# A change to a kernel

A Trainium2 kernel in raw Bass. Each change is traced through the code before it is run; then its result is given, and at the end why.

## The inputs

From the reference program:

~~~python
kernel_name = 'mk_recurrent_d2_jaxref_r8_03f8a8'
~~~

The reference program's inputs, by name, type and shape:

~~~text
L0_attn_x: float32 [8, 512, 128]
L0_attn_Wz: float32 [128, 128]
L0_attn_bz: float32 [128]
L0_attn_Wx: float32 [128, 128]
L0_attn_bx: float32 [128]
L0_attn_WB: float32 [128, 16]
L0_attn_bB: float32 [16]
L0_attn_WC: float32 [128, 16]
L0_attn_bC: float32 [16]
L0_attn_Wdt: float32 [128, 128]
L0_attn_bdt: float32 [128]
L0_attn_A_log: float32 [128, 16]
L0_attn_Wout: float32 [128, 128]
L0_attn_bout: float32 [128]
L0_ffn_router_w: float32 [8, 128]
L0_ffn_w1_w: float32 [8, 512, 128]
L0_ffn_w1_b: float32 [8, 512]
L0_ffn_w2_w: float32 [8, 128, 512]
L0_ffn_w2_b: float32 [8, 128]
L0_ffn_wg_w: float32 [8, 512, 128]
L0_ffn_wg_b: float32 [8, 512]
L1_attn_WQ: float32 [128, 128]
L1_attn_WK: float32 [128, 128]
L1_attn_WV: float32 [128, 128]
L1_ffn_w_ln1: float32 [128]
L1_ffn_Wq: float32 [128, 1024]
L1_ffn_Wkva: float32 [128, 48]
L1_ffn_Wkvb: float32 [16, 512]
L1_ffn_Wo: float32 [1024, 128]
L1_ffn_w_ln2: float32 [128]
L1_ffn_Wgate: float32 [128, 8]
L1_ffn_expert_bias: float32 [8]
L1_ffn_Wg: float32 [8, 128, 64]
L1_ffn_Wu: float32 [8, 128, 64]
L1_ffn_Wd: float32 [8, 64, 128]
L1_ffn_sWg: float32 [1, 128, 64]
L1_ffn_sWu: float32 [1, 128, 64]
L1_ffn_sWd: float32 [1, 64, 128]
~~~

## The kernel

This version passes the check below. Parts that the changes do not touch are left out, as marked.

~~~python
from contextlib import ExitStack
import numpy as np
import concourse.bass as bass
from concourse import mybir
ACT = mybir.ActivationFunctionType
ALU = mybir.AluOpType
AX = mybir.AxisListType
BF16 = mybir.dt.bfloat16
F32 = mybir.dt.float32
F32R = mybir.dt.float32r
I32 = mybir.dt.int32
U32 = mybir.dt.uint32
B, L, D, N = 8, 512, 128, 16
TB = L // 128
NT = B * TB
E0, F0 = 8, 512
TILE = 256
NTILE = 2 * B * L // TILE + E0 - 1
CLUMP = 3
KA, KB, KC = 400.0, 420.0, 440.0
FC = F0 // 128
H, DH, R, ROPE, NOPE = 16, 64, 16, 32, 32
E1, I1 = 8, 64
EPS = 1e-5
THETA = 100000.0
BIG = 1e30
TABLES = {ACT.Exp: ("exp",), ACT.Tanh: ("exp", "gelu"), ACT.Gelu: ("gelu",), ACT.Ln: ("ln",)}
SWITCH = 40.0
LAG = {"pe": 197.0, "dve": 130.0, "act": 152.0, "pool": 70.0, "sp": 2500.0}
TO = {"pe": 80.0, "dve": 0.0, "act": 0.0, "pool": 25.0, "sp": 0.0}
class Step:
    func = None
    def __init__(self, lane, emit, after, ns, key, sem, inc, lag):
        self.lane, self.emit, self.ns, self.key = lane, emit, ns, key
        self.after = [a for a in after if a is not None]
        self.sem, self.inc, self.lag, self.value = sem, inc, lag, None
class Queues:
    def __init__(self, sems):
        self.sems, self.steps, self.key = sems, [], 0.0
    def add(self, lane, emit, after=(), ns=100.0, sem=None, lag=None):
        lag = lag or LAG[lane]
        s = Step(lane, emit, after, ns, (self.key, len(self.steps)), sem or self.sems[lane], 16 if sem else 1, lag)
        self.steps.append(s)
        return s
# ... lines 45 to 59 left out
        for _ in self.steps:
# ... lines 61 to 84 left out
    def emit(self, lane, eng):
        seen = {}
        for s in self.queue[lane]:
            need = {}
            for a in s.after:
                k = a.sem.name
                if a.value > seen.get(k, 0) and a.value > need.get(k, (0, None))[0]:
                    need[k] = (a.value, a.sem)
            for k, (value, sem) in need.items():
                eng.wait_ge(sem, value)
                seen[k] = value
            s.emit(eng).then_inc(s.sem, s.inc)
class Place:
    def __init__(self, nc):
        self.nc, self.at = nc, -(-nc.sbuf_base // 64) * 64
    def tensor(self, name, shape, dt=F32):
        size = 2 if dt == BF16 else 4
        for n in shape[1:]:
            size *= n
        t = self.nc.alloc_sbuf_tensor_at("t_" + name, list(shape), dt, offset=self.at)
        self.at += -(-size // 32) * 32
        assert self.at <= self.nc.sbuf_usable_end, (name, self.at)
        return t
class Ring:
    def __init__(self, bufs, after=()):
        self.bufs, self.i, self.last = list(bufs), 0, [tuple(after)] * len(bufs)
    def take(self):
        k = self.i % len(self.bufs)
        self.i += 1
        free = self.last[k]
        assert free is not None, "taken before it was handed back"
        self.last[k] = None
        return self.bufs[k], list(free), k
    def give(self, k, *steps):
        assert self.last[k] is None
        self.last[k] = steps
def host_constants():
    p = np.arange(128)
    ident = np.eye(128, dtype=np.float32)
# ... lines 124 to 130 left out
    mask = np.zeros((128, L), np.float32)
# ... lines 132 to 138 left out
    keys[0:32], keys[64:96] = np.tile(cos, (2, 1)), np.tile(sin, (2, 1))
    cos, sin = np.repeat(cos, 8, 0), np.repeat(sin, 8, 0)
    first = np.tile(8.0 - np.arange(8, dtype=np.float32), (128, 1))
    keep = np.ones((128, 8, NT), np.float32)
    keep[:, :, 0] = 0
    start = np.tile(TILE * np.arange(NTILE, dtype=np.float32), (128, 1))
# ... lines 145 to 147 left out
    cat = lambda *a: np.ascontiguousarray(np.concatenate([x.reshape(128, -1) for x in a], 1), np.float32)
# ... lines 149 to 153 left out
    }
def col(width):
    out, at = {}, 0
    for name, n in width:
        out[name] = (at, at + n)
        at += n
    return out, at
CP, CP_N = col([("ident", 128), ("first", 8)])
CA, CA_N = col([("gather", 128), ("keep", 8 * NT), ("start", NTILE), ("spread", 1024)])
CQ, CQ_N = col([("cos", L), ("sin", L), ("keys", L), ("half", 512)])
CB, CB_N = col([("tri", 128), ("mask", L)])
WA, WA_N = col([("z", 128), ("x", 128), ("dt", 128), ("B", 128), ("C", 128), ("router", 8)])
WQ, WQ_N = col([("rope", 512), ("key", 128)])
WM, WM_N = col([("g", 640), ("u", 640), ("gate", 8), ("v", 128)])
BV, BV_N = col([("z", 1), ("x", 1), ("B", 1), ("C", 1), ("dt", 1), ("A", 16), ("ln1", 1), ("ln2", 1)])
WF, WF_N = col([("out", 128), ("bout", 128)])
WG, WG_N = col([("qT", 128), ("kT", 128), ("down", 640), ("ebias", 8)])
GN = F0 + FC
UN = 2 * F0 + FC + D
def host_layout(x):
    g = lambda n: np.asarray(x[n])
    cat = lambda *a: np.ascontiguousarray(np.concatenate([t.reshape(128, -1) for t in a], 1))
    zero = lambda *s: np.zeros(s, np.float32)
    wB, wC = g("L0_attn_WB"), g("L0_attn_WC")
    out = {"x": np.ascontiguousarray(g("L0_attn_x"))}
    out["wa"] = cat(g("L0_attn_Wz"), g("L0_attn_Wx"), g("L0_attn_Wdt"), np.tile(wB, (1, 8)), np.tile(wC, (1, 8)),
                    g("L0_ffn_router_w").T)
    rep = lambda v: np.tile(v, 8).reshape(128, 1)
    out["bv"] = cat(g("L0_attn_bz"), g("L0_attn_bx"), rep(g("L0_attn_bB")), rep(g("L0_attn_bC")), g("L0_attn_bdt"),
                    g("L0_attn_A_log").reshape(16, 128).T, g("L1_ffn_w_ln1"), g("L1_ffn_w_ln2"))
    gu = lambda w, s: cat(w.transpose(1, 0, 2), s[0], zero(128, 64))
    down = zero(5, 128, 128)
    down[:4] = g("L1_ffn_Wd").reshape(4, 128, 128)
    down[4, :64] = g("L1_ffn_sWd")[0]
    row = lambda v: np.tile(v.reshape(1, -1), (128, 1))
    out["wf"] = cat(g("L0_attn_Wout"), row(g("L0_attn_bout")))
    out["wg"] = cat(g("L1_attn_WQ").T, g("L1_attn_WK").T, down.transpose(1, 0, 2), row(g("L1_ffn_expert_bias")))
    wq = g("L1_ffn_Wq").reshape(128, H, DH)
# ... lines 192 to 198 left out
    kvb = g("L1_ffn_Wkvb").reshape(R, H, NOPE).transpose(1, 2, 0)
    blocks = zero(4, 4, NOPE, 4, R)
    for h in range(4):
        blocks[:, h, :, h, :] = kvb.reshape(4, 4, NOPE, R)[:, h]
    out["wn"] = cat(rows(wqn), rows(blocks), rows(g("L1_ffn_Wo").reshape(H, DH, 128)[:, :NOPE]))
    out["wm"] = cat(gu(g("L1_ffn_Wg"), g("L1_ffn_sWg")), gu(g("L1_ffn_Wu"), g("L1_ffn_sWu")), g("L1_ffn_Wgate"), g("L1_attn_WV"))
    fold = lambda b: b.reshape(E0, FC, 128).transpose(0, 2, 1)
    out["weg"] = np.ascontiguousarray(np.concatenate([g("L0_ffn_wg_w").transpose(0, 2, 1), fold(g("L0_ffn_wg_b"))], 2))
    out["weu"] = np.ascontiguousarray(np.concatenate([
# ... lines 208 to 211 left out
def recurrent_moe_block(nc, a, dbg=None):
    ctx = ExitStack()
    place = Place(nc)
    sb = place.tensor
    sem = lambda name: ctx.enter_context(nc.semaphore(name))
    q = Queues({lane: sem("s_" + lane) for lane in ("sp", "pe", "act", "dve", "pool")})
    def cols(ap):
        n = 1
        for s in ap.shape[1:]:
            n *= s
        return n
    def act(out, in_, func, after=(), bias=None, scale=1.0):
        ns = 0.833 * cols(in_) + 90 + 90 * ((bias is not None) + (not isinstance(scale, float)))
        kw = {} if bias is None else {"bias": bias}
        s = q.add("act", lambda e: e.activation(out, in_, func, scale=scale, **kw), after, ns)
        s.func = func
        return s
    def tt(lane, out, x, y, op, after=()):
        ns = (cols(out) + 66) / 0.96 if lane == "dve" else 2.1 * cols(out) + 150
        return q.add(lane, lambda e: e.tensor_tensor(out, x, y, op), after, ns)
    def ts(lane, out, x, s1, s2, op0, op1=None, after=(), half=True):
        c = cols(out)
        ns = (c * (0.5 if half else 1) + 66 + 60 * (not isinstance(s1, float)) + 60 * isinstance(s2, bass.AP)) / 0.96 if lane == "dve" else 0.9 * c + 150
        kw = {} if op1 is None else {"op1": op1}
        return q.add(lane, lambda e: e.tensor_scalar(out, x, s1, s2, op0=op0, **kw), after, ns)
    def stt(out, x, s, y, op0, op1, after=()):
        return q.add("dve", lambda e: e.scalar_tensor_tensor(out, x, s, y, op0, op1), after, (cols(out) + 80) / 0.96)
    def copy(out, x, after=(), half=False):
        return q.add("dve", lambda e: e.tensor_copy(out, x), after, (cols(out) * (0.5 if half else 1) + 66) / 0.96)
    def reduce(out, x, op, after=()):
        return q.add("dve", lambda e: e.tensor_reduce(out, x, AX.X, op), after, (cols(x) + 66) / 0.96)
    def dma(out, in_, slot, after=(), ns=None, lag=2500.0):
        raw = lambda x: x.bitcast(F32) if x.dtype == F32R else x
        return q.add("sp", lambda e: e.dma_start(raw(out), raw(in_)), after, ns or 60.0, sem=slot, lag=lag)
    def memset(lane, ap, v, after=()):
        return q.add(lane, lambda e: e.memset(ap, v), after, 60 + cols(ap) * 0.8)
    def mm(parts, after=()):
        ns = 0.0
        for o, w, x, _, _ in parts:
            n = cols(x)
            if w.dtype == F32:
                ns += max(4 * n * 0.4167, 110) / (4 if w.shape[1] <= 32 and len(parts) % 4 == 0 else 1)
            elif w.dtype == F32R:
                ns += max(n * 0.4167, 105)
            else:
                ns += max(n * 0.4167, 58)
        def emit(e):
            for o, w, x, start, stop in parts:
                i = e.matmul(o, w, x, start=start, stop=stop, skip_group_check=True)
            return i
        return q.add("pe", emit, after, ns)
    def transposes(parts, after=()):
        def emit(e):
            for o, x, i in parts:
                r = e.transpose(o, x, i)
            return r
        return q.add("pe", emit, after, 110.0 * len(parts))
    def f(t):
        return t.bitcast(F32)
    def split(hi, lo, src, after, lo_lane="pool", hi_lane="act", lo_after=()):
        h = act(hi, src, ACT.Copy, after) if hi_lane == "act" else copy(hi, src, after)
        l = tt(lo_lane, lo, src, f(hi), ALU.subtract, [h, *lo_after])
        return h, l
    def three(out, w, x):
        (wh, wl), (xh, xl) = w, x
        return [(out, wh, xh), (out, wh, xl), (out, wl, xh)]
    def group(parts):
        n = len(parts)
        return [(o, w, x, i == 0, i == n - 1) for i, (o, w, x) in enumerate(parts)]
    X = sb("X", [128, NT, D])
    XN = sb("XN", [128, NT, D])
# ... lines 283 to 293 left out
    gate = [sb(f"gate{i}", [128, NT]) for i in range(2)]
# ... lines 295 to 336 left out
    place.at = region_w
    wq_h, wq_l = sb("wq_h", [128, WQ_N], F32R), sb("wq_l", [128, WQ_N], F32R)
    wl_h, wl_l = sb("wl_h", [128, H * R], F32R), sb("wl_l", [128, H * R], F32R)
    wm_h, wm_l = sb("wm_h", [128, WM_N], F32R), sb("wm_l", [128, WM_N], F32R)
    m1_h, m1_l = sb("m1_h", [128, 128], F32R), sb("m1_l", [128, 128], F32R)
    down = sb("down", [128, 5, 128])
    wvo = sb("wvo", [128, 2, 128])
    cq = sb("cq", [128, 3 * L])
# ... lines 345 to 347 left out
    raw_w = sb("raw_w", [128, WM_N])
# ... lines 349 to 386 left out
    ident = cp[:, CP["ident"][0]:CP["ident"][1]]
# ... lines 388 to 414 left out
    W = lambda name: (wa_h[:, WA[name][0]:WA[name][1]], wa_l[:, WA[name][0]:WA[name][1]])
    ps = [ctx.enter_context(nc.psum_tensor(f"ps{i}", [128, 512], F32)) for i in range(8)]
    misc = Ring([ps[0]])
# ... lines 418 to 422 left out
    Xs = nc.dram_tensor("sorted_x", (NTILE * TILE, D), F32, kind="Internal").ap()
    Ys = nc.dram_tensor("sorted_y", (NTILE * TILE, D), F32, kind="Internal").ap()
# ... lines 425 to 430 left out
    def layer_norm(b, dst, after, extra_after=()):
        st, free, k = stat.take()
        T = slice(TB * b, TB * (b + 1))
# ... lines 434 to 446 left out
        return out
    def transpose_split(src, b, after):
        p, pf, pk = misc.take()
        t = transposes([(p[:, 128 * i:128 * (i + 1)], src[:, TB * b + i, :], ident) for i in range(TB)], [*after, *pf, in_cp])
        (h, l), xf, xk = xnT.take()
        hi = act(h[:, :], p[:, :], ACT.Copy, [t, *xf])
        lo = tt("dve", l[:, :], p[:, :], f(h[:, :]), ALU.subtract, [hi, *xf])
        misc.give(pk, lo)
        return (h, l), [hi, lo], xk
    def project(w, x, after):
        p, pf, pk = misc.take()
        m = mm(group(three(p[:, :], w, (x[0][:, :], x[1][:, :]))), [*after, *pf])
        return p, m, pk
# ... lines 460 to 472 left out
        p, m, pk = project(W("dt"), x, after)
        x_last.append(m)
        t1, f1, k1 = tmp.take()
# ... lines 476 to 485 left out
        p, m, pk = project(W("x"), x, after)
# ... lines 487 to 501 left out
        p, m, pk = project(W("B"), x, after)
# ... lines 503 to 505 left out
        p, m, pk = project(W("C"), x, after)
# ... lines 507 to 510 left out
        p, m, pk = project(W("z"), x, after)
# ... lines 512 to 557 left out
        p, pf, pk = misc.take()
# ... lines 559 to 570 left out
        nd = layer_norm(b, XN, [in_x[b // 4]])
        xn_done.append(nd)
        p, pf, pk = r_ga.take()
        t = transposes([(p[:, 128 * i:128 * (i + 1)], XN[:, TB * b + i, :], ident) for i in range(TB)], [*nd, *pf, in_cp])
        x, xf, xk = tmp.take()
        e = act(x[:, :], p[:, :], ACT.Copy, [t, *xf])
        r_ga.give(pk, e)
        p, pf, pk = r_ga.take()
# ... lines 579 to 583 left out
    def front(b):
        q.key = 33.0 * (b - 1) - 10
        x, xs, xk = transpose_split(XN, b, xn_done[b])
        xl, fronts[b] = ssm_front(b, x, [*xs, *wa_done])
        xnT.give(xk, *xl)
    def pick(lg, oh1, oh2, m1, m2, t, r, first, after, n, t2):
        bc = lambda v: v.unsqueeze(2).to_broadcast([128, n, 8])
        fb = first.unsqueeze(1).to_broadcast([128, n, 8])
        x = lg
        w = list(after)
        out = []
        for oh, m in ((oh1, m1), (oh2, m2)):
            a1 = reduce(m, x, ALU.max, w)
            a2 = tt("dve", t, x, bc(m), ALU.is_equal, [a1])
            a3 = tt("dve", t, t, fb, ALU.mult, [a2])
            a4 = reduce(r, t, ALU.max, [a3])
            a5 = tt("dve", oh, t, bc(r), ALU.is_equal, [a4])
            out += [a1, a5]
            if oh is oh1:
                x = t2
                w = [stt(x, oh, -BIG, lg, ALU.mult, ALU.add, [a5]), a5]
        return out
# ... lines 606 to 617 left out
        p, pf, pk = r_eo.take()
        tri = cb[:, CB["tri"][0]:CB["tri"][1]]
        m = mm([(p[:, 0:256], tri, hot[:, :], True, True), (p[:, 256:512], ones_b[:, :], hot[:, :], True, True)], [h, cb_done, c_ones, *pf])
        k1 = copy(tot[:, :].rearrange("p (e t) -> p e t", t=NT), p[:, 256:512].rearrange("p (t e) -> p e t", e=8), [m])
# ... lines 622 to 652 left out
    xt_ring, xT_ring, ge_ring, hd_ring, yt_ring = Ring(xt_b), Ring(xT_b), Ring(ge_b, [cb_done]), Ring(hd_b), Ring(yt_b)
    def expert_weights(dst, src, slot, i, after):
        def load(e):
            r = e.value_load(texp_i[0:1, i:i + 1], min_val=0, max_val=E0 - 1)
            return e.dma_start(dst[:, :], src[bass.ds(r, 1), :, :].rearrange("e p n -> p (e n)"))
        return q.add("sp", load, after, 300.0, sem=slot, lag=4000.0)
    def moe_in(i, scattered, table):
        (k, wg), wf_, wr = wg_ring.take()
        lw = expert_weights(wg, a["weg"], s_wg[k], i, [table, *wf_])
        (xk_, xt), xf, xr = xt_ring.take()
        lx = dma(xt[:, :, :], Xs[TILE * i:TILE * (i + 1), :].rearrange("(j p) d -> p j d", p=128), s_xt[xk_], [*scattered, *xf])
        p, pf, pk = r_eo.take()
# ... lines 665 to 695 left out
        p, pf, pk = r_eo.take()
        parts = []
# ... lines 698 to 711 left out
        def out(i):
            q.key = 66.0 + 6.0 * i
            written.append(moe_out(i, tiles[i], table))
# ... lines 715 to 729 left out
    def combine(b, written, slots, gates, s_done):
        (k, gt), gf, gk = gt_ring.take()
        mo, mf, mk = mo_ring.take()
        th, hf, hk = th_ring.take()
# ... lines 734 to 746 left out
        T = slice(TB * b, TB * (b + 1))
# ... lines 748 to 783 left out
    in_wm = dma(raw_w[:, :], a["wm"], sem("s_b0"), over)
# ... lines 785 to 787 left out
    in_cq = dma(cq[:, :], a["cq"][:, :3 * L], sem("s_b4"), over)
    in_hf = dma(raw_h[:, :], a["cq"][:, 3 * L:], sem("s_b5"), over)
    mask = cb[:, CB["mask"][0]:CB["mask"][1]]
    q.key = 399.0
    n_gu = WM["v"][0]
    w1_ = ts("dve", raw_w[:, :n_gu], raw_w[:, :n_gu], BVc("ln2"), None, ALU.mult, after=[in_wm])
    wm_done = split(wm_h[:, :], wm_l[:, :], raw_w[:, :], [w1_], lo_lane="dve")
    w2_ = ts("dve", raw_q[:, :512], raw_q[:, :512], BVc("ln1"), 0.125, ALU.mult, ALU.mult, after=[in_wq])
    w3_ = ts("dve", raw_q[:, 512:], raw_q[:, 512:], BVc("ln1"), None, ALU.mult, after=[in_wq])
    k0 = 512
    w4_ = ts("dve", raw_q[:, k0 + 64:k0 + 80], raw_q[:, k0 + 64:k0 + 80], -1.0, None, ALU.mult, after=[w3_])
    wq_done = split(wq_h[:, :], wq_l[:, :], raw_q[:, :], [w2_, w3_, w4_], lo_lane="dve")
    p, pf, pk = misc.take()
    m = mm([(p[:, 64 * g:64 * (g + 1)], raw_n[:, 128 * g:128 * (g + 1)], raw_n[:, 512 + 64 * g:512 + 64 * (g + 1)], True, True) for g in range(4)], [in_wn, *pf])
    w5_ = ts("dve", raw_n[:, 0:256].rearrange("p (j r h) -> p j h r", j=2, r=R), p[:, 0:256].rearrange("p (j h r) -> p j h r", j=2, r=R), BVc("ln1"), 0.125, ALU.mult, ALU.mult, after=[m], half=False)
    wl_done = split(wl_h[:, :], wl_l[:, :], raw_n[:, 0:256], [w5_], lo_lane="dve")
    misc.give(pk, w5_)
    p, pf, pk = misc.take()
    m = mm([(p[64 * (g % 2):64 * (g % 2 + 1), 128 * (g // 2):128 * (g // 2 + 1)], raw_n[:, 512 + 64 * g:512 + 64 * (g + 1)],
             raw_n[:, 768 + 128 * g:768 + 128 * (g + 1)], True, True) for g in range(4)], [in_wn, *pf])
    wvo_done = copy(wvo[:, :, :], p[:, 0:256].rearrange("p (j c) -> p j c", j=2), [m])
    misc.give(pk, wvo_done)
    G = lambda name: raw_g[:, WG[name][0]:WG[name][1]]
    p, pf, pk = misc.take()
    m = mm([(p[:, 0:128], G("qT"), G("kT"), True, True)], [in_wg, *pf])
    w6_ = ts("dve", raw_g[:, 0:128], p[:, 0:128], float(D) ** -0.5, None, ALU.mult, after=[m], half=False)
    m1_done = split(m1_h[:, :], m1_l[:, :], raw_g[:, 0:128], [w6_], lo_lane="dve")
    misc.give(pk, w6_)
    dn_done = ts("dve", down[:, :, :], G("down").rearrange("p (i c) -> p i c", i=5), 0.5, None, ALU.mult, after=[in_wg])
    eb_done = copy(ebias[:, :], G("ebias"), [in_wg])
    hf_done = copy(half[:, :], raw_h[0:16, :], [in_hf])
    prep = [*wm_done, *wq_done, *wl_done, wvo_done, *m1_done, dn_done, eb_done, hf_done, in_cq]
    every = [*moe_done, *prep]
    o2_done = memset("dve", f(ones2[:, :]), 1.0, every)
    kone, vone = [], []
# ... lines 823 to 826 left out
    R_ = lambda bufs: Ring(bufs, every)
    yT, pk_r, rt_r, qg_r = R_(yT_b), R_(pk_b), R_(rt_b), R_(list(enumerate(qg_b)))
    K_r, v_r, pt_r, qm_r = R_(list(enumerate(zip(KH_b, KL_b)))), R_(list(zip(v1_b, vl_b))), R_(pt_b), R_(qm_b)
    nm_r, row_r, ysb_r, yn_r, yf_r = R_(list(enumerate(nm_b))), R_(list(enumerate(row_b))), R_(ysb_b), R_(yn_b), R_(yf_b)
    s1_r, hm_r, cT_r, wk_r, rc_r, rt8_r, ch_r = R_(s1_b), R_(hm_b), R_(cT_b), rt_r, R_(rc_b), R_(rt8_b), R_(ch_b)
    qg_r.last[2] = (*every, *x1_done)
    misc = Ring(ps[0:3], every)
# ... lines 834 to 837 left out
    s_K = [[sem(f"s_K{i}{j}") for j in range(4)] for i in range(2)]
    s_nm = [sem(f"s_nm{i}") for i in range(3)]
    s_row = [sem(f"s_row{i}") for i in range(2)]
    def tsplit(src, b, after):
        p, pf, pk = misc.take()
        t = transposes([(p[:, 128 * i:128 * (i + 1)], src[:, i, :], ident) for i in range(TB)], [*after, *pf, in_cp])
        (h, l), xf, xk = yT.take()
        hi = act(h[:, :], p[:, :], ACT.Copy, [t, *xf])
        lo = tt("dve", l[:, :], p[:, :], f(h[:, :]), ALU.subtract, [hi, *xf])
        misc.give(pk, lo)
        return (h, l), [hi, lo], xk, t
    def proj(w, x, after):
        p, pf, pk = misc.take()
        m = mm(group(three(p[:, :], w, (x[0][:, :], x[1][:, :]))), [*after, *pf])
        return p, m, pk
    def head_part(b, st):
        T = slice(TB * b, TB * (b + 1))
        base = [x1_done[b], *prep, *xn_done[b]]
        nd = layer_norm(b, XN, base)
        st["xn"] = nd
        sc = wkr[:, TB * b:TB * (b + 1)]
        a1 = tt("dve", sc, rstd[:, T], rstd[:, T], ALU.mult, [*nd])
        a2 = tt("dve", sc, sc, mv[:, T, 1], ALU.mult, [a1])
        a3 = ts("dve", sc, sc, EPS, None, ALU.add, after=[a2])
        a4 = q.add("pool", lambda e: e.tensor_tensor(sc, sc, mhalf, ALU.pow), [a3, c_mh], 1000)
        xr, rf, rk = rt_r.take()
        xr = xr[:, :].rearrange("p (t d) -> p t d", t=TB)
        rs = [ts("dve", xr[:, t, :], XN[:, TB * b + t, :], wkr[:, TB * b + t:TB * b + t + 1], None, ALU.mult, after=[a4, nd[t], *rf]) for t in range(TB)]
        x, xs, xk, st["xt"] = tsplit(XN[:, T, :], b, nd)
        st["rs"] = rs
        yield
        p, m, pk = proj((m1_h[:, :], m1_l[:, :]), x, [*xs, *m1_done])
        st["qmm"] = m
        (qh, ql), qf, qk = qm_r.take()
        e1 = act(qh[:, :], p[:, :], ACT.Copy, [m, *qf])
        e2 = tt("dve", ql[:, :], p[:, :], f(qh[:, :]), ALU.subtract, [e1, *qf])
        misc.give(pk, e2)
        st["qm"] = (qh, ql, [e1, e2], qk)
        yield
        (v1, vl), vf, vk = v_r.take()
        p, pf, pk = misc.take()
        vh_, vl_ = wm_h[:, WM["v"][0]:WM["v"][1]], wm_l[:, WM["v"][0]:WM["v"][1]]
        parts = []
        for t in range(TB):
            sl = slice(128 * t, 128 * (t + 1))
            parts += group([(p[:, sl], x[0][:, sl], vh_), (p[:, sl], x[0][:, sl], vl_), (p[:, sl], x[1][:, sl], vh_)])
        m = st["vm"] = mm(parts, [*xs, *wm_done, *pf])
        ev = act(v1[:, :, 0:128], p[:, :].rearrange("p (t d) -> p t d", t=TB), ACT.Copy, [m, *vf, *vone])
        misc.give(pk, ev)
        st["x"] = (x, xs, xk)
        yield
        xr_x, rs_, rk_, tr = tsplit(xr[:, :, :], b, rs)
        rt_r.give(rk, tr)
        st["xr"] = (xr_x, rs_, rk_)
        yield
        p, m, pk = proj((wq_h[:, 512:640], wq_l[:, 512:640]), xr_x, [*rs_, *wq_done])
        st["qlast"] = [m]
        (kh, kf, kk), (kl, kf2, kk2) = pk_r.take(), pk_r.take()
        t1, f1, k1 = rt_r.take()
# ... lines 897 to 900 left out
        b3 = tt("dve", t1[0:32, :], t1[0:32, :], t2[0:32, :], ALU.add, [b1, b2])
        b4 = copy(t1[32:64, :], p[32:64, :], [m, *f1])
        misc.give(pk, b1, b2, b4)
        b5 = act(kh[0:64, :], t1[0:64, :], ACT.Copy, [b3, b4, *kf])
        b6 = tt("dve", kl[0:64, :], t1[0:64, :], f(kh[0:64, :]), ALU.subtract, [b5, *kf2])
        rt_r.give(k1, b6)
        rt_r.give(k2, b3)
        (ki, (KH, KL)), Kf, Kk = K_r.take()
        kd = []
        for j, (dst, src, dep) in enumerate(((KH, kh, b5), (KL, kl, b6))):
            for o in range(2):
                kd.append(dma(dst[48 * o:48 * (o + 1), :], src[0:48, :], s_K[ki][2 * j + o], [dep, *Kf]))
        pk_r.give(kk, *kd[0:2], b6)
        pk_r.give(kk2, *kd[2:4])
        st["K"] = (KH, KL, [*kd, *kone], Kk)
        yield
        p, pf, pk = misc.take()
        lh, ll = wq_h[:, 512 + 32:512 + 48], wq_l[:, 512 + 32:512 + 48]
        parts = []
        for t in range(TB):
            o, sl = p[:, 16 * t:16 * (t + 1)], slice(128 * t, 128 * (t + 1))
            parts += group([(o, xr_x[0][:, sl], lh), (o, xr_x[0][:, sl], ll), (o, xr_x[1][:, sl], lh)])
        m = mm(parts, [*rs_, *wq_done, *pf])
        st["qlast"].append(m)
        el = copy(vl[:, :, 0:16], p[:, 0:64].rearrange("p (t d) -> p t d", t=TB), [m, *vf, *vone])
        misc.give(pk, el)
        st["v"] = (v1, vl, ev, el, vk)
        yield
    def query_pair(b, st, j):
        x, xs, xk = st["xr"]
# ... lines 931 to 933 left out
        (t1, f1, k1), (t2, f2, k2), (t3, f3, k3), (t4, f4, k4) = (rt_r.take() for _ in range(4))
        a1 = tt("dve", t1[:, :], pE[:, :], c, ALU.mult, [mE, *f1])
        a2 = tt("dve", t2[:, :], pO[:, :], s_, ALU.mult, [mO, *f2])
        a3 = tt("dve", t3[:, :], pE[:, :], s_, ALU.mult, [mE, *f3])
# ... lines 938 to 943 left out
        for src, dep in ((t1, a5), (t3, a6)):
# ... lines 945 to 951 left out
        p, m, pk = proj((wl_h[:, 128 * j:128 * (j + 1)], wl_l[:, 128 * j:128 * (j + 1)]), x, [*xs, *wl_done])
# ... lines 953 to 958 left out
        (gi, qg), gf, gk = qg_r.take()
        ds = []
        for i, (ph, pl, kh, kl, (dh, dl)) in enumerate(packs):
            for n, (src, dep, k) in enumerate(((ph, dh, kh), (pl, dl, kl))):
# ... lines 963 to 965 left out
                ds.append(d)
        Qs[2 * b + j] = dict(qg=qg, loaded=ds, k=gk, free=gf, used=[], rows=[], norms=[])
        yield
    def max_bank(parts, out, w, after):
        p, pf, pk = sm_r.take()
        m = mm([(p[:, w * i:w * (i + 1)], x, y, True, True) for i, (x, y) in enumerate(parts)], [*after, *pf])
        rs = [q.add("dve", lambda e, i=i: e.tensor_tensor_reduce(p[:, w * i:w * (i + 1)], p[:, w * i:w * (i + 1)], mask[:, L - w:L], -1.0, BIG, ALU.add, ALU.min, out[i]),
                    [m, cb_done], (w + 74) / 0.96) for i in range(len(parts))]
        sm_r.give(pk, *rs)
        return m, rs
    def causal_cut(t, heads, after):
        return q.add("pool", lambda e: e.affine_select(t, t, [[0, heads], [1, 128]] if heads > 1 else [[1, 128]], ALU.is_ge, 0.0, base=0, channel_multiplier=-1), after, 130 + 0.9 * 128 * heads)
    def maxima(b, st, Q, g4):
        KH, KL, kd, _ = st["K"]
        qg = Q["qg"]
        (ni, (nmx, nmt)), nf, nk = nm_r.take()
        rs = []
        need = [*Q["loaded"], *kd, *nf]
        for qb in range(TB):
            per = (4, 2, 1, 1)[qb]
            w = 128 * (qb + 1)
            for h0 in range(0, 4, per):
                hs = range(h0, h0 + per)
                m, r = max_bank([(qg[0:96, 4 * g4 + h, 128 * qb:128 * (qb + 1)], KH[0:96, 0:w]) for h in hs], [nmx[:, TB * h + qb:TB * h + qb + 1] for h in hs], w, need)
                rs += r
                Q["used"].append(m)
            yield
        c = finish_max(rs, nmx, nmt, 4)
        d = dma(qg[96:97, 4 * g4:4 * g4 + 4, :], nmt[:, :], s_nm[ni], [c, *Q["free"]])
        nm_r.give(nk, d)
        Q["rows"].append(d)
        yield
    def finish_max(rs, nmx, nmt, heads):
        n = TB * heads
        p, pf, pk = misc.take()
        t = transposes([(p[0:n, 0:128], nmx[:, 0:n], ident)], [*rs, *pf])
        c = act(nmt[0:n, :], p[0:n, 0:128], ACT.Copy, [t])
        misc.give(pk, c)
        return c
    def attend(b, st, Q, g4, rows):
        KH, KL, kd, _ = st["K"]
        qg = Q["qg"]
        v1, vl, ev, el, _ = st["v"]
# ... lines 1009 to 1036 left out
        p, pf, pk = misc.take()
# ... lines 1038 to 1041 left out
        yn, yfree, _ = st["yn"]
# ... lines 1043 to 1051 left out
    def latents_back(b, st, j, norms):
        yn, _, yk = st["yn"]
        p, pf, pk = misc.take()
        t = transposes([(p[:, 128 * i:128 * (i + 1)], yn[:, i, :], ident) for i in range(TB)], [*norms, *pf])
        yn_r.give(yk, t)
        if j == 0:
            st["yf"] = yf_r.take()
        yf, ff, _ = st["yf"]
        c = act(yf[:, j, :], p[:, :], ACT.Copy, [t, *ff])
        misc.give(pk, c)
        st.setdefault("yfd", []).append(c)
    def single(b, st):
        x, xs, xk = st["x"]
        qh, ql, qd, qk = st["qm"]
        v1, vl, ev, el, vk = st["v"]
        (ni, (nmx, nmt)), nf, nk = nm_r.take()
        need = [*xs, *qd, *nf]
        rs, used = [], []
        for qb in range(TB):
            w = 128 * (qb + 1)
            qs = slice(128 * qb, 128 * (qb + 1))
            m, r = max_bank([(qh[:, qs], x[0][:, 0:w])], [nmx[:, qb:qb + 1]], w, need)
            rs += r
            used.append(m)
        c = finish_max(rs, nmx, nmt, 1)
        (ri, row), rf, rk = row_r.take()
        d = dma(row[:, :], nmt[0:TB, :], s_row[ri], [c, *rf])
# ... lines 1079 to 1081 left out
        for kb in range(TB):
# ... lines 1083 to 1094 left out
            tiles.append((pt, e, tk))
        row_r.give(rk, *used)
        qm_r.give(qk, *used)
        yT.give(xk, st["vm"], st["qmm"], *used)
        s1, sf, sk = s1_r.take()
        outs = []
        mms = []
# ... lines 1102 to 1116 left out
        for _, _, tk in tiles:
# ... lines 1118 to 1120 left out
    def tail_part(b, st, single_out):
        T = slice(TB * b, TB * (b + 1))
        x = XN[:, T, :]
        yf, _, yk = st["yf"]
        p, pf, pk = misc.take()
        parts = []
# ... lines 1127 to 1134 left out
        wk, wf__, wkk = wk_r.take()
        sq = [q.add("act", lambda e, t=t: e.activation(wk[:, 128 * t:128 * (t + 1)], x[:, t, :], ACT.Square, accum_out=ms[:, t:t + 1]), [x2, *sf, *wf__], 300) for t in range(TB)]
        wk_r.give(wkk, *sq)
        a1 = ts("dve", ms[:, 0:4], ms[:, 0:4], 1.0 / D, EPS, ALU.mult, ALU.add, after=sq)
        a2 = q.add("pool", lambda e: e.tensor_tensor(ms[:, 0:4], ms[:, 0:4], mhalf, ALU.pow), [a1, c_mh], 1000)
        xr, rf, rk = rt_r.take()
        xr = xr[:, :].rearrange("p (t d) -> p t d", t=TB)
        rs = [ts("dve", xr[:, t, :], x[:, t, :], ms[:, t:t + 1], None, ALU.mult, after=[a2, x2, *rf]) for t in range(TB)]
        rc_r.give(sk, *rs)
        yield
        xT_, xs, xk, tr = tsplit(xr[:, :, :], b, rs)
        rt_r.give(rk, tr)
        yield
        p, pf, pk = misc.take()
        gh, gl = wm_h[:, WM["gate"][0]:WM["gate"][1]], wm_l[:, WM["gate"][0]:WM["gate"][1]]
        parts = []
        for t in range(TB):
            o, sl = p[:, 8 * t:8 * (t + 1)], slice(128 * t, 128 * (t + 1))
            parts += group([(o, xT_[0][:, sl], gh), (o, xT_[1][:, sl], gh), (o, xT_[0][:, sl], gl), (o, xT_[1][:, sl], gl)])
        mr = mm(parts, [*xs, *wm_done, *pf])
        (lg, o1, o2, t1, cm, sm), gf, gk = rt8_r.take()
        v3 = lambda t: t[:, :].rearrange("p (t e) -> p t e", e=8)
        l1 = tt("dve", v3(lg), p[:, 0:8 * TB].rearrange("p (t e) -> p t e", e=8), ebias[:, :].unsqueeze(1).to_broadcast([128, TB, 8]), ALU.add, [mr, eb_done, *gf])
        misc.give(pk, l1)
        yield
        hs, used = [None] * 5, [mr]
        def expert(i):
            pg, mg, kg = proj((wm_h[:, 128 * i:128 * (i + 1)], wm_l[:, 128 * i:128 * (i + 1)]), xT_, [*xs, *wm_done])
            th, hf_, hk_ = rt_r.take()
            a1 = act(th[:, :], pg[:, :], ACT.Tanh, [mg, *hf_], scale=0.5)
            hm, mf, mk = hm_r.take()
            a2 = stt(hm[:, :], th[:, :], 1.0, pg[:, :], ALU.add, ALU.mult, [a1, *mf])
            rt_r.give(hk_, a2)
            misc.give(kg, a2)
            pu, mu, ku = proj((wm_h[:, 640 + 128 * i:640 + 128 * (i + 1)], wm_l[:, 640 + 128 * i:640 + 128 * (i + 1)]), xT_, [*xs, *wm_done])
            a3 = tt("dve", hm[:, :], pu[:, :], hm[:, :], ALU.mult, [a2, mu])
            misc.give(ku, a3)
            used.extend((mg, mu))
            hs[i] = (hm, a3, mk)
        m1, m2, r_ = sm[:, 0:4], sm[:, 4:8], sm[:, 8:12]
        done = pick(v3(lg), v3(o1), v3(o2), m1, m2, v3(t1), r_, cp[:, CP["first"][0]:CP["first"][1]], [l1, *gf], TB, v3(cm))
        d = tt("dve", m2, m2, m1, ALU.subtract, done)
        e = act(m2, m2, ACT.Exp, [d])
        s = ts("dve", m1, m2, 1.0, None, ALU.add, after=[e, d])
# ... lines 1179 to 1185 left out
        cv = ch[:, :].rearrange("p (t l e) -> p t l e", t=TB, l=2)
        c4 = copy(cv[:, :, 0, :], v3(o1), [c3, *cf_])
        c5 = tt("dve", cv[:, :, 1, :], v3(o1), f(cv[:, :, 0, :]), ALU.subtract, [c4, *cf_])
        rt8_r.give(gk, c5)
        for i in (4, 0, 1, 2, 3):
            expert(i)
            yield
        p, pf, pk = misc.take()
        t_ = transposes([(p[0:16, 128 * t:128 * (t + 1)], f(ch[:, 16 * t:16 * (t + 1)]), ident) for t in range(TB)], [c4, c5, *pf])
        ch_r.give(ck, t_)
        cT, tf, tk = cT_r.take()
# ... lines 1197 to 1212 left out
        p, pf, pk = misc.take()
        parts = []
        for t in range(TB):
            sl = slice(128 * t, 128 * (t + 1))
            parts += group([(p[:, sl], hs[i][0][:, sl], down[:, i, :]) for i in range(5)])
        m = mm(parts, [*(h[1] for h in hs), dn_done, *pf])
        for i in (4, 0, 1, 2, 3):
            hm_r.give(hs[i][2], m)
        wk, wf__, wkk = wk_r.take()
        wv = wk[:, :].rearrange("p (t d) -> p t d", t=TB)
        f1 = tt("dve", wv, p[:, :].rearrange("p (t d) -> p t d", t=TB), x, ALU.add, [m, x2, *wf__])
        misc.give(pk, f1)
        th, hf_, hk_ = rt_r.take()
# ... lines 1226 to 1229 left out
        s1, sd, sk1, _ = single_out
# ... lines 1231 to 1237 left out
    def stage_a(i):
        b, j = divmod(i, 2)
        if j == 0:
            state[b] = {}
            yield from head_part(b, state[b])
        yield from query_pair(b, state[b], j)
        if j == 1:
            yT.give(state[b]["xr"][2], *state[b]["qlast"])
    def stage_b(i):
        b, j = divmod(i, 2)
        for g4 in range(2):
            yield from maxima(b, state[b], Qs[i], g4)
        if j == 0:
            yield from single(b, state[b])
    def stage_c(i):
        b, j = divmod(i, 2)
        st = state[b]
        for g4 in range(2):
            yield from attend(b, st, Qs[i], g4, Qs[i]["rows"][g4])
        qg_r.give(Qs[i]["k"], *Qs[i]["used"])
        latents_back(b, st, j, Qs[i]["norms"])
        yield
        if j == 1:
            K_r.give(st["K"][3], *Qs[i - 1]["used"], *Qs[i]["used"])
            v_r.give(st["v"][4], *Qs[i]["norms"], *st["single"][3])
            yield from tail_part(b, st, st["single"])
    def side_by_side(i, stages):
        stages = [[stage, n, 0] for stage, n in stages]
        while stages:
            s = min(stages, key=lambda s: (s[2] + 0.5) / s[1])
            q.key = 400.0 + 30.0 * (i + (s[2] + 0.5) / s[1])
            s[2] += 1
            if next(s[0], "end") == "end":
                stages.remove(s)
# ... lines 1272 to 1283 left out
        def _(e):
            q.emit("sp", e)
            last = {}
            for s in q.queue["sp"] + q.queue["pool"]:
                if s.inc == 16:
                    last[s.sem.name] = s
            for s in last.values():
                e.wait_ge(s.sem, s.value)
        @block.tensor
        def _(e):
            q.emit("pe", e)
        @block.scalar
        def _(e):
            q.emit("act", e)
        @block.vector
        def _(e):
            q.emit("dve", e)
        @block.gpsimd
        def _(e):
            q.emit("pool", e)
    ctx.close()
    return q
def kernel(**inputs):
    import concourse.bacc as bacc
    from concourse.bass_utils import run_bass_kernel_spmd
    nc = bacc.Bacc("TRN2", target_bir_lowering=False, num_devices=1)
    arrays = {**host_layout(inputs), **host_constants()}
    args = {n: nc.dram_tensor(n, v.shape, mybir.dt.from_np(v.dtype), kind="ExternalInput").ap() for n, v in arrays.items()}
    args["out"] = nc.dram_tensor("out_0_dram", (B, L, D), F32, kind="ExternalOutput").ap()
    recurrent_moe_block(nc, args)
    r = run_bass_kernel_spmd(nc, [arrays], core_ids=[0])
    return r.results[0]["out_0_dram"]
~~~

## The check

Each version is built for the chip and then run in the instruction-level simulator with its race detector on. The run must end, and the outputs must be finite and agree with the reference within bounds. A version can fail by a data race, a semaphore race, a deadlock, NaN or inf, wrong values, a read of memory that it has not written, or a refusal by the build. The simulator fills memory that was never written with NaN and refuses most reads of bytes that still belong to an earlier tile.

## Change 1, to the kernel above

~~~diff
--- before.py
+++ after.py
@@ -164,7 +164,7 @@
 CB, CB_N = col([("tri", 128), ("mask", L)])
 WA, WA_N = col([("z", 128), ("x", 128), ("dt", 128), ("B", 128), ("C", 128), ("router", 8)])
 WQ, WQ_N = col([("rope", 512), ("key", 128)])
-WM, WM_N = col([("g", 640), ("u", 640), ("gate", 8), ("v", 128)])
+WM, WM_N = col([("g", 640), ("u", 640), ("v", 128)])
 BV, BV_N = col([("z", 1), ("x", 1), ("B", 1), ("C", 1), ("dt", 1), ("A", 16), ("ln1", 1), ("ln2", 1)])
 WF, WF_N = col([("out", 128), ("bout", 128)])
 WG, WG_N = col([("qT", 128), ("kT", 128), ("down", 640), ("ebias", 8)])
@@ -181,7 +181,7 @@
     rep = lambda v: np.tile(v, 8).reshape(128, 1)
     out["bv"] = cat(g("L0_attn_bz"), g("L0_attn_bx"), rep(g("L0_attn_bB")), rep(g("L0_attn_bC")), g("L0_attn_bdt"),
                     g("L0_attn_A_log").reshape(16, 128).T, g("L1_ffn_w_ln1"), g("L1_ffn_w_ln2"))
-    gu = lambda w, s: cat(w.transpose(1, 0, 2), s[0], zero(128, 64))
+    gu = lambda w, s, r: cat(w.transpose(1, 0, 2), s[0], r, zero(128, 64 - r.shape[1]))
     down = zero(5, 128, 128)
     down[:4] = g("L1_ffn_Wd").reshape(4, 128, 128)
     down[4, :64] = g("L1_ffn_sWd")[0]
@@ -201,7 +201,7 @@
     for h in range(4):
         blocks[:, h, :, h, :] = kvb.reshape(4, 4, NOPE, R)[:, h]
     out["wn"] = cat(rows(wqn), rows(blocks), rows(g("L1_ffn_Wo").reshape(H, DH, 128)[:, :NOPE]))
-    out["wm"] = cat(gu(g("L1_ffn_Wg"), g("L1_ffn_sWg")), gu(g("L1_ffn_Wu"), g("L1_ffn_sWu")), g("L1_ffn_Wgate"), g("L1_attn_WV"))
+    out["wm"] = cat(gu(g("L1_ffn_Wg"), g("L1_ffn_sWg"), g("L1_ffn_Wgate")), gu(g("L1_ffn_Wu"), g("L1_ffn_sWu"), zero(128, 0)), g("L1_attn_WV"))
     fold = lambda b: b.reshape(E0, FC, 128).transpose(0, 2, 1)
     out["weg"] = np.ascontiguousarray(np.concatenate([g("L0_ffn_wg_w").transpose(0, 2, 1), fold(g("L0_ffn_wg_b"))], 2))
     out["weu"] = np.ascontiguousarray(np.concatenate([
@@ -250,9 +250,9 @@
         for o, w, x, _, _ in parts:
             n = cols(x)
             if w.dtype == F32:
-                ns += max(4 * n * 0.4167, 110) / (4 if w.shape[1] <= 32 and len(parts) % 4 == 0 else 1)
+                ns += max(4 * n * 0.4167, 213) / (4 if w.shape[1] <= 32 and len(parts) % 4 == 0 else 1)
             elif w.dtype == F32R:
-                ns += max(n * 0.4167, 105)
+                ns += n * 0.4167 if n >= 256 else 213
             else:
                 ns += max(n * 0.4167, 58)
         def emit(e):
@@ -337,7 +337,8 @@
     place.at = region_w
     wq_h, wq_l = sb("wq_h", [128, WQ_N], F32R), sb("wq_l", [128, WQ_N], F32R)
     wl_h, wl_l = sb("wl_h", [128, H * R], F32R), sb("wl_l", [128, H * R], F32R)
-    wm_h, wm_l = sb("wm_h", [128, WM_N], F32R), sb("wm_l", [128, WM_N], F32R)
+    wm_h, wm_l = sb("wm_h", [128, WM["v"][0]], F32R), sb("wm_l", [128, WM["v"][0]], F32R)
+    wv = sb("wv", [128, 128])
     m1_h, m1_l = sb("m1_h", [128, 128], F32R), sb("m1_l", [128, 128], F32R)
     down = sb("down", [128, 5, 128])
     wvo = sb("wvo", [128, 2, 128])
@@ -791,7 +792,8 @@
     q.key = 399.0
     n_gu = WM["v"][0]
     w1_ = ts("dve", raw_w[:, :n_gu], raw_w[:, :n_gu], BVc("ln2"), None, ALU.mult, after=[in_wm])
-    wm_done = split(wm_h[:, :], wm_l[:, :], raw_w[:, :], [w1_], lo_lane="dve")
+    wm_done = split(wm_h[:, :], wm_l[:, :], raw_w[:, :n_gu], [w1_], lo_lane="dve")
+    wv_done = copy(wv[:, :], raw_w[:, n_gu:], [in_wm])
     w2_ = ts("dve", raw_q[:, :512], raw_q[:, :512], BVc("ln1"), 0.125, ALU.mult, ALU.mult, after=[in_wq])
     w3_ = ts("dve", raw_q[:, 512:], raw_q[:, 512:], BVc("ln1"), None, ALU.mult, after=[in_wq])
     k0 = 512
@@ -816,7 +818,7 @@
     dn_done = ts("dve", down[:, :, :], G("down").rearrange("p (i c) -> p i c", i=5), 0.5, None, ALU.mult, after=[in_wg])
     eb_done = copy(ebias[:, :], G("ebias"), [in_wg])
     hf_done = copy(half[:, :], raw_h[0:16, :], [in_hf])
-    prep = [*wm_done, *wq_done, *wl_done, wvo_done, *m1_done, dn_done, eb_done, hf_done, in_cq]
+    prep = [*wm_done, wv_done, *wq_done, *wl_done, wvo_done, *m1_done, dn_done, eb_done, hf_done, in_cq]
     every = [*moe_done, *prep]
     o2_done = memset("dve", f(ones2[:, :]), 1.0, every)
     kone, vone = [], []
@@ -838,14 +840,19 @@
     s_K = [[sem(f"s_K{i}{j}") for j in range(4)] for i in range(2)]
     s_nm = [sem(f"s_nm{i}") for i in range(3)]
     s_row = [sem(f"s_row{i}") for i in range(2)]
-    def tsplit(src, b, after):
+    def tsplit(src, b, after, whole=False):
         p, pf, pk = misc.take()
         t = transposes([(p[:, 128 * i:128 * (i + 1)], src[:, i, :], ident) for i in range(TB)], [*after, *pf, in_cp])
         (h, l), xf, xk = yT.take()
         hi = act(h[:, :], p[:, :], ACT.Copy, [t, *xf])
         lo = tt("dve", l[:, :], p[:, :], f(h[:, :]), ALU.subtract, [hi, *xf])
-        misc.give(pk, lo)
-        return (h, l), [hi, lo], xk, t
+        xf = None
+        if whole:
+            w, wf_, wk = rt_r.take()
+            c = act(w[:, :], p[:, :], ACT.Copy, [t, *wf_])
+            xf = (w, c, wk)
+        misc.give(pk, lo, xf and xf[1])
+        return (h, l), [hi, lo], xk, t, xf
     def proj(w, x, after):
         p, pf, pk = misc.take()
         m = mm(group(three(p[:, :], w, (x[0][:, :], x[1][:, :]))), [*after, *pf])
@@ -863,7 +870,7 @@
         xr, rf, rk = rt_r.take()
         xr = xr[:, :].rearrange("p (t d) -> p t d", t=TB)
         rs = [ts("dve", xr[:, t, :], XN[:, TB * b + t, :], wkr[:, TB * b + t:TB * b + t + 1], None, ALU.mult, after=[a4, nd[t], *rf]) for t in range(TB)]
-        x, xs, xk, st["xt"] = tsplit(XN[:, T, :], b, nd)
+        x, xs, xk, st["xt"], (xf, xfull, kf_) = tsplit(XN[:, T, :], b, nd, whole=True)
         st["rs"] = rs
         yield
         p, m, pk = proj((m1_h[:, :], m1_l[:, :]), x, [*xs, *m1_done])
@@ -876,17 +883,13 @@
         yield
         (v1, vl), vf, vk = v_r.take()
         p, pf, pk = misc.take()
-        vh_, vl_ = wm_h[:, WM["v"][0]:WM["v"][1]], wm_l[:, WM["v"][0]:WM["v"][1]]
-        parts = []
-        for t in range(TB):
-            sl = slice(128 * t, 128 * (t + 1))
-            parts += group([(p[:, sl], x[0][:, sl], vh_), (p[:, sl], x[0][:, sl], vl_), (p[:, sl], x[1][:, sl], vh_)])
-        m = st["vm"] = mm(parts, [*xs, *wm_done, *pf])
+        m = mm([(p[:, 128 * t:128 * (t + 1)], xf[:, 128 * t:128 * (t + 1)], wv[:, :], True, True) for t in range(TB)], [xfull, wv_done, *pf])
+        rt_r.give(kf_, m)
         ev = act(v1[:, :, 0:128], p[:, :].rearrange("p (t d) -> p t d", t=TB), ACT.Copy, [m, *vf, *vone])
         misc.give(pk, ev)
         st["x"] = (x, xs, xk)
         yield
-        xr_x, rs_, rk_, tr = tsplit(xr[:, :, :], b, rs)
+        xr_x, rs_, rk_, tr, _ = tsplit(xr[:, :, :], b, rs)
         rt_r.give(rk, tr)
         st["xr"] = (xr_x, rs_, rk_)
         yield
@@ -903,7 +906,6 @@
         misc.give(pk, b1, b2, b4)
         b5 = act(kh[0:64, :], t1[0:64, :], ACT.Copy, [b3, b4, *kf])
         b6 = tt("dve", kl[0:64, :], t1[0:64, :], f(kh[0:64, :]), ALU.subtract, [b5, *kf2])
-        rt_r.give(k1, b6)
         rt_r.give(k2, b3)
         (ki, (KH, KL)), Kf, Kk = K_r.take()
         kd = []
@@ -915,13 +917,8 @@
         st["K"] = (KH, KL, [*kd, *kone], Kk)
         yield
         p, pf, pk = misc.take()
-        lh, ll = wq_h[:, 512 + 32:512 + 48], wq_l[:, 512 + 32:512 + 48]
-        parts = []
-        for t in range(TB):
-            o, sl = p[:, 16 * t:16 * (t + 1)], slice(128 * t, 128 * (t + 1))
-            parts += group([(o, xr_x[0][:, sl], lh), (o, xr_x[0][:, sl], ll), (o, xr_x[1][:, sl], lh)])
-        m = mm(parts, [*rs_, *wq_done, *pf])
-        st["qlast"].append(m)
+        m = transposes([(p[:, 16 * t:16 * (t + 1)], t1[32:48, 128 * t:128 * (t + 1)], ident[32:48, 32:48]) for t in range(TB)], [b4, *pf])
+        rt_r.give(k1, b6, m)
         el = copy(vl[:, :, 0:16], p[:, 0:64].rearrange("p (t d) -> p t d", t=TB), [m, *vf, *vone])
         misc.give(pk, el)
         st["v"] = (v1, vl, ev, el, vk)
@@ -968,8 +965,9 @@
         yield
     def max_bank(parts, out, w, after):
         p, pf, pk = sm_r.take()
-        m = mm([(p[:, w * i:w * (i + 1)], x, y, True, True) for i, (x, y) in enumerate(parts)], [*after, *pf])
-        rs = [q.add("dve", lambda e, i=i: e.tensor_tensor_reduce(p[:, w * i:w * (i + 1)], p[:, w * i:w * (i + 1)], mask[:, L - w:L], -1.0, BIG, ALU.add, ALU.min, out[i]),
+        n = parts[0][1].shape[-1]
+        m = mm([(p[:, n * i:n * (i + 1)], x, y, True, True) for i, (x, y) in enumerate(parts)], [*after, *pf])
+        rs = [q.add("dve", lambda e, i=i: e.tensor_tensor_reduce(p[:, n * i:n * i + w], p[:, n * i:n * i + w], mask[:, L - w:L], -1.0, BIG, ALU.add, ALU.min, out[i]),
                     [m, cb_done], (w + 74) / 0.96) for i in range(len(parts))]
         sm_r.give(pk, *rs)
         return m, rs
@@ -982,11 +980,11 @@
         rs = []
         need = [*Q["loaded"], *kd, *nf]
         for qb in range(TB):
-            per = (4, 2, 1, 1)[qb]
+            per = (2, 2, 1, 1)[qb]
             w = 128 * (qb + 1)
             for h0 in range(0, 4, per):
                 hs = range(h0, h0 + per)
-                m, r = max_bank([(qg[0:96, 4 * g4 + h, 128 * qb:128 * (qb + 1)], KH[0:96, 0:w]) for h in hs], [nmx[:, TB * h + qb:TB * h + qb + 1] for h in hs], w, need)
+                m, r = max_bank([(qg[0:96, 4 * g4 + h, 128 * qb:128 * (qb + 1)], KH[0:96, 0:max(w, 256)]) for h in hs], [nmx[:, TB * h + qb:TB * h + qb + 1] for h in hs], w, need)
                 rs += r
                 Q["used"].append(m)
             yield
@@ -1070,7 +1068,7 @@
         for qb in range(TB):
             w = 128 * (qb + 1)
             qs = slice(128 * qb, 128 * (qb + 1))
-            m, r = max_bank([(qh[:, qs], x[0][:, 0:w])], [nmx[:, qb:qb + 1]], w, need)
+            m, r = max_bank([(qh[:, qs], x[0][:, 0:max(w, 256)])], [nmx[:, qb:qb + 1]], w, need)
             rs += r
             used.append(m)
         c = finish_max(rs, nmx, nmt, 1)
@@ -1095,7 +1093,7 @@
             tiles.append((pt, e, tk))
         row_r.give(rk, *used)
         qm_r.give(qk, *used)
-        yT.give(xk, st["vm"], st["qmm"], *used)
+        yT.give(xk, st["qmm"], *used)
         s1, sf, sk = s1_r.take()
         outs = []
         mms = []
@@ -1142,35 +1140,36 @@
         rs = [ts("dve", xr[:, t, :], x[:, t, :], ms[:, t:t + 1], None, ALU.mult, after=[a2, x2, *rf]) for t in range(TB)]
         rc_r.give(sk, *rs)
         yield
-        xT_, xs, xk, tr = tsplit(xr[:, :, :], b, rs)
+        xT_, xs, xk, tr, _ = tsplit(xr[:, :, :], b, rs)
         rt_r.give(rk, tr)
         yield
+        hs, used = [None] * 5, []
+        def expert(i):
+            n = 128 if i < 4 else 64
+            pg, mg, kg = proj((wm_h[:, 128 * i:128 * (i + 1)], wm_l[:, 128 * i:128 * (i + 1)]), xT_, [*xs, *wm_done])
+            th, hf_, hk_ = rt_r.take()
+            a1 = act(th[0:n, :], pg[0:n, :], ACT.Tanh, [mg, *hf_], scale=0.5)
+            lg = act(th[64:72, :], pg[64:72, :], ACT.Copy, [mg, *hf_]) if i == 4 else None
+            hm, mf, mk = hm_r.take()
+            a2 = stt(hm[0:n, :], th[0:n, :], 1.0, pg[0:n, :], ALU.add, ALU.mult, [a1, *mf])
+            misc.give(kg, a2, lg)
+            pu, mu, ku = proj((wm_h[:, 640 + 128 * i:640 + 128 * (i + 1)], wm_l[:, 640 + 128 * i:640 + 128 * (i + 1)]), xT_, [*xs, *wm_done])
+            a3 = tt("dve", hm[0:n, :], pu[0:n, :], hm[0:n, :], ALU.mult, [a2, mu])
+            misc.give(ku, a3)
+            used.extend((mg, mu))
+            hs[i] = (hm, a3, mk)
+            if i < 4:
+                rt_r.give(hk_, a2)
+            return th, a2, lg, hk_
+        th, a2, lt, hk_ = expert(4)
         p, pf, pk = misc.take()
-        gh, gl = wm_h[:, WM["gate"][0]:WM["gate"][1]], wm_l[:, WM["gate"][0]:WM["gate"][1]]
-        parts = []
-        for t in range(TB):
-            o, sl = p[:, 8 * t:8 * (t + 1)], slice(128 * t, 128 * (t + 1))
-            parts += group([(o, xT_[0][:, sl], gh), (o, xT_[1][:, sl], gh), (o, xT_[0][:, sl], gl), (o, xT_[1][:, sl], gl)])
-        mr = mm(parts, [*xs, *wm_done, *pf])
+        mr = transposes([(p[:, 8 * t:8 * (t + 1)], th[64:72, 128 * t:128 * (t + 1)], ident[64:72, 64:72]) for t in range(TB)], [lt, *pf])
+        rt_r.give(hk_, a2, mr)
         (lg, o1, o2, t1, cm, sm), gf, gk = rt8_r.take()
         v3 = lambda t: t[:, :].rearrange("p (t e) -> p t e", e=8)
         l1 = tt("dve", v3(lg), p[:, 0:8 * TB].rearrange("p (t e) -> p t e", e=8), ebias[:, :].unsqueeze(1).to_broadcast([128, TB, 8]), ALU.add, [mr, eb_done, *gf])
         misc.give(pk, l1)
         yield
-        hs, used = [None] * 5, [mr]
-        def expert(i):
-            pg, mg, kg = proj((wm_h[:, 128 * i:128 * (i + 1)], wm_l[:, 128 * i:128 * (i + 1)]), xT_, [*xs, *wm_done])
-            th, hf_, hk_ = rt_r.take()
-            a1 = act(th[:, :], pg[:, :], ACT.Tanh, [mg, *hf_], scale=0.5)
-            hm, mf, mk = hm_r.take()
-            a2 = stt(hm[:, :], th[:, :], 1.0, pg[:, :], ALU.add, ALU.mult, [a1, *mf])
-            rt_r.give(hk_, a2)
-            misc.give(kg, a2)
-            pu, mu, ku = proj((wm_h[:, 640 + 128 * i:640 + 128 * (i + 1)], wm_l[:, 640 + 128 * i:640 + 128 * (i + 1)]), xT_, [*xs, *wm_done])
-            a3 = tt("dve", hm[:, :], pu[:, :], hm[:, :], ALU.mult, [a2, mu])
-            misc.give(ku, a3)
-            used.extend((mg, mu))
-            hs[i] = (hm, a3, mk)
         m1, m2, r_ = sm[:, 0:4], sm[:, 4:8], sm[:, 8:12]
         done = pick(v3(lg), v3(o1), v3(o2), m1, m2, v3(t1), r_, cp[:, CP["first"][0]:CP["first"][1]], [l1, *gf], TB, v3(cm))
         d = tt("dve", m2, m2, m1, ALU.subtract, done)
@@ -1187,7 +1186,7 @@
         c4 = copy(cv[:, :, 0, :], v3(o1), [c3, *cf_])
         c5 = tt("dve", cv[:, :, 1, :], v3(o1), f(cv[:, :, 0, :]), ALU.subtract, [c4, *cf_])
         rt8_r.give(gk, c5)
-        for i in (4, 0, 1, 2, 3):
+        for i in range(4):
             expert(i)
             yield
         p, pf, pk = misc.take()
@@ -1214,7 +1213,7 @@
         parts = []
         for t in range(TB):
             sl = slice(128 * t, 128 * (t + 1))
-            parts += group([(p[:, sl], hs[i][0][:, sl], down[:, i, :]) for i in range(5)])
+            parts += group([(p[:, sl], hs[i][0][:, sl], down[:, i, :]) for i in range(4)] + [(p[:, sl], hs[4][0][0:64, sl], down[0:64, 4, :])])
         m = mm(parts, [*(h[1] for h in hs), dn_done, *pf])
         for i in (4, 0, 1, 2, 3):
             hm_r.give(hs[i][2], m)
~~~

### Trace

1. Hunks in order.
- `WM` drops "gate"; v sits at 1280..1408.
- `gu` puts `Wgate` into columns 576..584 of the g block; u keeps 64 zeros.
- `mm` cost numbers change: schedule only.
- `wm_h/wm_l` shrink to 1280 columns; new fp32 `wv`, copied from `raw_w[:, 1280:]`; `wv_done` joins `prep`.
- `tsplit(whole=True)`: a second ScalarE read `c` of the `misc` bank `p` into an `rt_r` buffer.
- V projection: four fp32 matmuls of `xf` with `wv`.
- Latent: transposes of `t1[32:48]`; `k1` is handed back later.
- `max_bank`: stride `n`, moving width `max(w, 256)`, `per` (2,2,1,1).
- `yT.give` loses `st["vm"]`.
- `expert`: `n` rows, new ScalarE read `lg` of `pg[64:72]`; expert 4 first; router logits by transposes of `th[64:72]`.
- Down projection: K=64 for expert 4.

2. Host layout. g = 512 + 64 + 8 + 56 = 640; u = 512 + 64 + 0 + 64 = 640; v = 128; total 1408 = `WM_N`. `w1_` scales `raw_w[:, :1280]` by ln2, which still covers the gate columns, as the old `n_gu` of 1288 did. `wv_done` reads columns 1280 onward after `in_wm`, disjoint from what `w1_` writes, and is in `every`. SBUF per partition: `wm_h/l` lose 2×136×4 = 1088 B, `wv` adds 512 B. Space shrinks.

3. The bank `p` in `tsplit`, first trip b=0, `whole=True`. Accesses to the 2 KiB bank, all 128 partitions:
- `t`: TensorE writes, after `pf`.
- `hi = act(h, p[:, :], Copy, [t, *xf])`: ScalarE read.
- `lo = tt("dve", l, p[:, :], f(h), subtract, [hi, *xf])`: VectorE read.
- `c = act(w, p[:, :], Copy, [t, *wf_])`: ScalarE read, new.

In the passing code `lo` waits on `hi`, so the two engines never sit on the bank together. Is `c` ordered against `lo`? `c.after` is `[t, *wf_]`; `wf_` are the steps after which `rt_r` hands the buffer out, all traced before `lo` existed. `lo.after` is `[hi, *xf]`, which predates `c`. Neither names the other.

4. Could a semaphore count order them anyway? `emit` waits only for `a.value` of steps in `after`. The lines that order the queues and assign values (45 to 84) are left out. Two cases cover the ScalarE queue. If `c` follows `hi`: `hi` has value v on `s_act`, `lo` starts at `s_act >= v`, and `c` (value above v) starts at about that moment, both reading 512 columns. If `c` precedes `hi`: the wait for `hi` would cover `c`. Both carry the same `q.key` and `hi` has the lower index; `hi` is ready at `t` and a free `yT` slot, `c` at `t` and a free `rt_r` slot. For b=0 both rings start from `every`, so both are ready together and the key `(self.key, len(self.steps))` favours `hi`. A step queued between them on ScalarE would order `c` after `lo` only if it waited, directly or through other steps, on `s_dve` at or above `lo`'s value; nothing forces that. The pair recurs for b = 0..7, eight chances.

5. Does read against read matter? The Trainium skill, page "PSUM — Partial Sum Buffer", states that two different engines on one bank × quadrant at the same time raise a collision error, ScalarE read with VectorE read included, and that colliding readers mostly get wrong data. Its rule is to guard by bank × quadrant with semaphores. `c` and `lo` cover all four quadrants of the same bank with no semaphore between them. This is an unordered PSUM bank conflict, first met in `head_part` of b=0.

6. Release of that bank: `misc.give(pk, lo, xf and xf[1])` names both readers; `None` is filtered by `Step`. The next TensorE write is ordered. The reassignment `xf = None` follows the use of `*xf` in the `after` lists, and the lambdas capture `h`, `l`, `p`. No issue there.

7. `expert(4)`: `pg` bank. `a1` reads `pg[0:64]` on ScalarE, `a2` reads `pg[0:64]` on VectorE after `a1`, `lg` reads `pg[64:72]` on ScalarE with no order against `a2`. Partitions 0..63 are quadrants 0 and 1, 64..71 is quadrant 2. The same page says different quadrants of one bank run clean, so this pair is legal on the chip. `misc.give(kg, a2, lg)` covers both readers. `th[0:64]` and `th[64:72]` are disjoint; `mr` waits on `lt`; `rt_r.give(hk_, a2, mr)` names both readers.

8. Written bytes of `hm` for expert 4: only rows 0..63 are written, and the down projection reads `hs[4][0][0:64, sl]` with `down[0:64, 4, :]`, both from partition 0. The group has `start` on expert 0 only, and five matmuls into `p[:, sl]`. Lines 1197 to 1212 (gating of `hm`) are left out; whether they touch `hm[64:]` of expert 4 is not printed. The last matmul uses fewer array rows than the four before it in the same bank; the page warns about different row tiles of one tiling mode, and for this mixed case the Trainium skill does not say.

9. Router values: output row 64+e of `pg` is weight column 512+64+e = 576+e, gate column e. Transposing `th[64:72, 128t:128(t+1)]` gives [128, 8] at `p[:, 8t:8t+8]`, the layout `l1` reads. Operand and identity both start at partition 64, a multiple of 32. The lo×lo product is dropped, a second-order term.

10. Latent: the old weights were `wq` columns 544..560, i.e. rows 32..48 of the key projection. `b4` copies `p[32:64]` to `t1[32:64]`, so `t1[32:48]` holds the same values. The transposes wait on `b4`, start at partition 32, and `rt_r.give(k1, b6, m)` covers `b5` through `b6` and the new reader. Removing this matmul from `st["qlast"]` is sound since it no longer reads `xr_x`.

11. `rt_r` occupancy. In `head_part`: `xr` and `xf` are held across two yields, then `t1` across one more; `tail_part` holds `th` only within one segment. `query_pair` takes four in a row. `Ring.take` asserts at build time if the round-robin index returns to a held buffer while other stages interleave. The size of `rt_b` and the stage weights are left out, so this count cannot be formed; it remains a possible build refusal.

12. `max_bank`: qb=0: n=256, two heads, columns 0..512; reduce over `[0:128]` and `[256:384]`. qb=1: n=256, w=256, two heads. qb=2: n=384; qb=3: n=512. All within one bank. `KH[0:96, 0:256]` and `x[0][:, 0:256]` are fully written under `kd` and `xs`. Columns past w are never reduced. In `single`, `yT.give` without `st["vm"]` is right, as V now reads `xf`, released by `rt_r.give(kf_, m)`.

13. Weighing. Layouts, indices and releases close. The ring assertion of step 11 would come first but is not shown by printed lines. The quadrant-disjoint pair in step 7 is allowed. The fault shown by printed lines is steps 3 to 5: ScalarE `c` and VectorE `lo` read one PSUM bank with no wait either way, from b=0. The forecast is a data race in the form of a PSUM bank conflict.

Verdict before the run: it fails with a data race (chance of passing: 17 in 100).

### Result

The version failed with a data race.

~~~text
PsumBankConflict: PSUM bank conflict (core 0): DVE READ(ps0) and the earlier Activation READ(ps0) both use PSUM bank 0, partitions 0-31, and nothing orders them: the earlier instruction is Activation instruction #503 and engine DVE is only synchronized with Activation instructions through #502.
Prior Instruction I-9716 : ACT Activation out=[dt.float32@t_rt1_193_set:[[512, 128], [1, 512]]] in=[dt.float32@ps0_set:[[512, 128], [1, 512]], 0, 1, 0] func=ActivationFunctionType.Copy  update:S[s_act]++1
Current Instruction I-12862 : DVE TensorTensor wait:S[s_act]>=502 out=[dt.float32r@t_yTl0_181_set:[[512, 128], [1, 512]]] in=[dt.float32@ps0_set:[[512, 128], [1, 512]], dt.float32@t_yTh0_180_set:[[512, 128], [1, 512]]] op=AluOpType.subtract  update:S[s_dve]++1
~~~

## Trying a fix

Steps 3 to 5 found this fault: the Activation READ(ps0) into `t_rt1` is `c`, instruction #503. The DVE READ(ps0) is `lo`, whose wait `S[s_act]>=502` stops one short. A repair can order the readers; `c` can wait on `lo`, which already waits on `hi`.

~~~diff
--- before.py
+++ after.py
@@ -850,5 +850,5 @@
         if whole:
             w, wf_, wk = rt_r.take()
-            c = act(w[:, :], p[:, :], ACT.Copy, [t, *wf_])
+            c = act(w[:, :], p[:, :], ACT.Copy, [t, lo, *wf_])
             xf = (w, c, wk)
         misc.give(pk, lo, xf and xf[1])
~~~

The readers of the bank now form the chain `hi`, `lo`, `c`, and the release already names `lo` and `c`. The new edge points to an earlier traced step, so it closes no cycle, and no buffer is added. Expert 4's `lg` and `a2` share a bank but not a quadrant. Remaining risks are the left-out gating lines, which may read unwritten rows of `hm`, and the mixed 128- and 64-row down projection. Chance of passing: 79 in 100.

The patched version passed the check.

The run confirms that `lo` in the `after` list of `c` orders the two reads of the bank; the patched version was not run on a chip. It cures the fault and keeps the change whole. It gives up the overlap of `c` with `lo`, and through `lo` the copy also waits for a free `yT` slot. The forecast's risk in the gating of `hm` was a guess at left-out lines; no failure came of it.

## Why change 1 failed

The deciding rule: accesses of two engines to one PSUM bank × quadrant must be ordered, two reads included. The Trainium skill, page "PSUM — Partial Sum Buffer", states it. Before the change `hi` and `lo` were the bank's only readers in `tsplit`, and `lo` waited on `hi`.

A chip could be harmed too, if the two reads overlap in time: that page reports a collision error, status 1004, and mostly wrong data for overlapping ScalarE and VectorE reads.

The trace in hindsight. Steps 3 to 5 decided it. One count in step 11 is false: `xr` in `head_part` is held across three yields, after `st["rs"] = rs`, after `st["qm"]` and after `st["x"]`, before `rt_r.give(rk, tr)`; only `xf` is held across two. The verdict does not rest on it. Step 4 inferred the queue order although the scheduler's lines are left out; the message confirms that `c` directly follows `hi`. The build succeeded, so the `Ring.take` assertion of step 11 did not fire. Steps 8 and 11 rested on left-out lines. The patched version keeps the `lg`/`a2` pair of step 7, the K=64 matmul of step 8 and the dropped lo×lo product of step 9; the check accepts them, and for step 8 the chip's behaviour stays open.

To carry over. When a change adds an access to a PSUM bank that another engine also reads or writes, check that waits, direct or through other steps, order the two wherever their quadrants overlap. Naming both readers at the bank's release orders only the next writer.
